# A change to a kernel

A Trainium2 kernel in raw Bass. Each change is traced through the code before it is run; then its result is given, and at the end why.

## The inputs

The reference program's inputs, by name, type and shape:

~~~text
x: float32 [3125, 128]
src: int32 [100000]
dst: int32 [100000]
edge_type_4: int32 [100000]
edge_weight: float32 [100000]
L0_gnn_W1w: float32 [128, 128]
L0_gnn_W1b: float32 [128]
L0_gnn_U1w: float32 [128, 128]
L0_gnn_U1b: float32 [128]
L0_gnn_W2w: float32 [128, 128]
L0_gnn_W2b: float32 [128]
L0_gnn_U2w: float32 [128, 128]
L0_gnn_U2b: float32 [128]
L0_gnn_W3w: float32 [128, 128]
L0_gnn_W3b: float32 [128]
L0_gnn_U3w: float32 [128, 128]
L0_gnn_U3b: float32 [128]
L0_gnn_bn_g: float32 [128]
L0_gnn_bn_b: float32 [128]
L0_gnn_m_w0: float32 [128, 128]
L0_gnn_m_b0: float32 [128]
L0_gnn_m_bng: float32 [128]
L0_gnn_m_bnb: float32 [128]
L0_gnn_m_w1: float32 [128, 128]
L0_gnn_m_b1: float32 [128]
L1_gnn_W: float32 [4, 128, 128]
L1_gnn_attn_src: float32 [4, 4, 32]
L1_gnn_attn_dst: float32 [4, 4, 32]
L1_gnn_bias: float32 [128]
L1_gnn_ln_gamma: float32 [128]
L1_gnn_ln_beta: float32 [128]
L2_gnn_q_w: float32 [128, 128]
L2_gnn_q_b: float32 [128]
L2_gnn_k_w: float32 [128, 128]
L2_gnn_v_w: float32 [128, 128]
L2_gnn_out_w: float32 [128, 128]
L2_gnn_out_b: float32 [128]
L2_gnn_g1: float32 [128]
L2_gnn_b1: float32 [128]
L2_gnn_lin1_w: float32 [512, 128]
L2_gnn_lin1_b: float32 [512]
L2_gnn_lin2_w: float32 [128, 512]
L2_gnn_lin2_b: float32 [128]
L2_gnn_g2: float32 [128]
L2_gnn_b2: float32 [128]
L3_gnn_Wm: float32 [257, 128]
L3_gnn_bm: float32 [128]
L3_gnn_W1: float32 [256, 128]
L3_gnn_b1: float32 [128]
L3_gnn_W2: float32 [128, 128]
L3_gnn_b2: float32 [128]
~~~

## The kernel

This version passes the check below. Parts that the changes do not touch are left out, as marked.

~~~python
from contextlib import ExitStack, contextmanager
import concourse.bass as bass
from concourse import mybir
F32 = mybir.dt.float32
F16 = mybir.dt.float16
BF16 = mybir.dt.bfloat16
I32 = mybir.dt.int32
ALU = mybir.AluOpType
ACT = mybir.ActivationFunctionType
AX = mybir.AxisListType
P = 128
N, D, E = 3125, 128, 100000
NB = -(-N // P)
NP = NB * P
TAIL = N - (NB - 1) * P
HALF = 14
BODY = 2 * HALF
TURNS = 28
T = BODY * TURNS
EP = P * T
LAST = E - (P - 1) * T
assert EP >= E and 0 < LAST <= T
# ... lines 23 to 25 left out
assert T == LOOPS * RING * HALF
# ... lines 27 to 31 left out
POOLED = BODY - PLACED
PAIRS = PLACED // 2
HOTS = 4
TABS = 4
SLOT = 132
HALF_N = N // 2
# ... lines 38 to 43 stand in the diff
H2, D2 = 8, 16
FF = 4
R1 = REL * D + 2 * RH
R2 = D + 2 * H2
HS = D + H1
# ... lines 49 to 65 left out
def spread(ap, axis, shape):
    return ap.unsqueeze(axis).broadcast_to(shape)
def hold(eng, sem, value):
    eng.wait_ge(sem, value)
    eng.nop(nofuse=True)
# ... lines 71 to 73 left out
    def sem(name):
        sems.append(nc.alloc_semaphore(f"{of}_{name}"))
        return sems[-1]
# ... lines 77 to 79 left out
def lanes(rows):
    return rows[0:EP, :].rearrange("(p t) f -> p t f", p=P)
def allocate(nc, ctx):
# ... lines 83 to 85 left out
    def dram(name, shape, dt=F32):
        return nc.dram_tensor(name, shape, dt, kind="Internal").ap()
    m.src = sb("src", [P, T + AHEAD], I32)
    m.src_rel = sb("src_rel", [P, T + AHEAD], I32)
    m.val = sb("val", [P, T])
    m.keep = sb("keep", [P, T + BODY])
    m.reset = sb("reset", [P, T + BODY])
# ... lines 93 to 102 left out
    m.ident = sb("ident", [P, P])
# ... lines 104 to 111 left out
    m.rows = sb("rows", [P, len(ROWS), D])
    m.w_rel = sb("w_rel", [P, REL, D])
    m.w3 = sb("w3", [P, 5, D])
    m.edge_w = sb("edge_w", [P, D])
    m.lane_end = sb("lane_end", [P, R1])
    m.order_w = sb("order_w", [P, 1])
    m.order_top = sb("order_top", [P, 1])
# ... lines 119 to 125 stand in the diff
    m.rows1 = dram("rows1", [EP + 1 + P, R1])
    m.rows2 = dram("rows2", [EP + 1 + P, R2])
    m.rows3 = dram("rows3", [EP + 1 + P, D])
    m.table1 = dram("table1", [NP * REL, HS])
    m.dst1 = dram("dst1", [NP, RH])
    m.query2 = dram("query2", [NP, D])
    m.table2 = dram("table2", [NP, 2 * D])
    m.table3 = dram("table3", [NP, D])
    return m
class Arena:
    def __init__(self, m):
        self.m, self.at = m, 0
    def __call__(self, *shape, dt=F32):
# ... lines 139 to 141 left out
        words = n if dt not in (BF16, F16) else -(-n // 2)
# ... lines 143 to 152 left out
def setup_phase(nc, m, I):
    with phase(nc, "setup_phase") as sem:
        A = Arena(m)
# ... lines 156 to 166 left out
        iota = A(P, dt=BF16)
# ... lines 168 to 174 left out
        deg, tot, incl, end1, tmp, ones_nb = (A(NB) for _ in range(6))
        count, firstf, whole = A(1), A(1), A(1)
        zeros = A(BODY * D)
# ... lines 178 to 184 stand in the diff
        const = sem("constants_made")
        l_dst, l_edge, l_x, l_prev = sem("dst_loaded"), sem("edges_loaded"), sem("x_loaded"), sem("prev_loaded")
# ... lines 187 to 190 left out
        hot_made = [sem(f"hot_made{h}") for h in range(2)]
# ... lines 192 to 195 left out
        l_src, srcf_made = sem("src_loaded"), sem("src_as_float")
        src_done, src_kept, src_stored = sem("src_turned"), sem("src_kept"), sem("src_stored")
        ids_made = sem("node_ids_made")
        ps = m.psum
        WGROUPS = SLOTS // 4
        (S_DSTF, S_LOI, S_HII, S_LO, S_HI, S_PREV) = range(1, 7)
        with nc.Block() as block:
            @block.gpsimd
            def _(eng):
                eng.memset(zeros, 0.0).then_inc(const, 1)
                eng.iota(iota_i, [[1, P]], base=0, channel_multiplier=0).then_inc(const, 1)
                eng.memset(nul, 0.0).then_inc(const, 1)
                eng.memset(m.ones[:, :], 1.0).then_inc(const, 1)
                eng.wait_ge(const, 4)
                eng.affine_select(out=m.ident[:, :], in_=m.ones[:, :], compare_op=ALU.is_equal, fill=0.0, base=0,
                                  pattern=[[-1, P]], channel_multiplier=1).then_inc(const, 1)
                eng.affine_select(out=m.lower[:, :], in_=m.ones[:, :], compare_op=ALU.is_gt, fill=0.0, base=0,
                                  pattern=[[-1, P]], channel_multiplier=1).then_inc(const, 1)
                eng.affine_select(out=m.tri[:, :], in_=m.ones[:, :], compare_op=ALU.is_ge, fill=0.0, base=0,
                                  pattern=[[1, P]], channel_multiplier=-1).then_inc(const, 1)
                eng.iota(spare_start, [[P, NB]], base=EP, channel_multiplier=1,
                         allow_small_or_imprecise_dtypes=True).then_inc(const, 1)
                eng.iota(m.spare[:, :], [[1, 1]], base=NP, channel_multiplier=1,
                         allow_small_or_imprecise_dtypes=True).then_inc(const, 1)
                eng.iota(spare_row, [[1, 1]], base=EP + 1, channel_multiplier=1,
                         allow_small_or_imprecise_dtypes=True).then_inc(const, 1)
                eng.iota(lane_base, [[1, 1]], base=-1, channel_multiplier=T,
                         allow_small_or_imprecise_dtypes=True).then_inc(const, 1)
# ... lines 224 to 232 stand in the diff
                eng.wait_ge(l_x, 32)
                eng.wait_ge(zeroed, 16 * ZEROS)
                eng.wait_ge(prep, S_START)
                for b in range(NB):
                    eng.indirect_dma_start(out=m.seg_rows[:, :],
                                           out_offset=bass.IndirectOffsetOnAxis(ap=m.start[:, b:b + 1], axis=0),
                                           in_=m.xN[:, b, :], in_offset=None).then_inc(scattered, 16)
                eng.wait_ge(scattered, 16 * NB)
            @block.sync
            def _(eng):
                eng.wait_ge(fixed, 6)
                for tile, name, s in ((dst, "dst", l_dst), (m.src[:, 0:T], "src", l_src),
                                      (typ, "edge_type_4", l_edge), (m.val[:, :], "edge_weight", l_edge)):
                    eng.dma_start(tile[0:112, :], I[name][0:112 * T].rearrange("(p t) -> p t", t=T)).then_inc(s, 16)
                    eng.dma_start(tile[112:127, :], I[name][112 * T:127 * T].rearrange("(p t) -> p t", t=T)).then_inc(s, 16)
                    eng.dma_start(tile[127:128, 0:LAST], I[name][127 * T:E].rearrange("(p t) -> p t", p=1)).then_inc(s, 16)
                eng.dma_start(prev_last[1:P, :], I["dst"][0:(P - 1) * T].rearrange("(p t) -> p t", t=T)[:, T - 1:T],
# ... lines 250 to 256 stand in the diff
                for rows, width in ((m.rows1, R1), (m.rows2, R2), (m.rows3, D)):
                    eng.dma_start(rows[EP + 1:EP + 1 + P, :], zeros[:, 0:width]).then_inc(zeroed, 16)
                eng.wait_ge(src_kept, 2)
                eng.dma_start(m.src_lanes[0:T, :].rearrange("(b p) l -> p b l", p=SRCB), turned_src[0:SRCB]).then_inc(src_stored, 16)
                eng.wait_ge(src_stored, 16)
            @block.scalar
            def _(eng):
# ... lines 264 to 267 left out
                eng.wait_ge(const, 1)
                eng.wait_ge(l_dst, 48)
                with eng.Fori(0, TURNS) as i:
                    eng.dma_start(lanes(m.seg_rows)[:, bass.ds(i * BODY, BODY), :].rearrange("p t f -> p (t f)"), zeros).then_inc(zeroed, 16)
# ... lines 272 to 274 left out
                for r, name in enumerate(ROWS):
                    eng.dma_start(m.rows[:, r, :], I[name].partition_broadcast(P)).then_inc(l_small, 16)
                eng.dma_start(m.w_rel[:, :, :], I["L1_gnn_W"].rearrange("r i o -> i r o")).then_inc(l_small, 16)
                for k, (name, at) in enumerate((("L3_gnn_Wm", 0), ("L3_gnn_Wm", D), ("L3_gnn_W1", 0), ("L3_gnn_W1", D), ("L3_gnn_W2", 0))):
                    eng.dma_start(m.w3[:, k, :], I[name][at:at + D, :]).then_inc(l_small, 16)
                eng.dma_start(m.edge_w[:, :], I["L3_gnn_Wm"][2 * D, :].partition_broadcast(P)).then_inc(l_small, 16)
# ... lines 281 to 286 stand in the diff
                                   ACT.Copy).then_inc(src_kept, 1)
                for g in range(WGROUPS):
                    eng.wait_ge(wt_done, g + 1)
                    eng.activation(m.wt[:, 4 * g:4 * g + 4, :], ps[:, g, :].rearrange("p (a b) -> p a b", b=P), ACT.Copy).then_inc(wt_kept, 1)
                for k, (c, w) in enumerate(CHUNKS):
                    eng.wait_ge(xt_done, k + 1)
                    eng.activation(m.xT[:, c:c + w], ps[:, k % 2, 0:w], ACT.Copy).then_inc(xt_kept, 1)
                eng.wait_ge(l_small, 16 * SMALL)
                eng.wait_ge(zeroed, 16 * ZEROS)
                for j in range(TABS):
                    eng.dma_start(m.tabs[j][0:NP, :].rearrange("(p r) f -> p (r f)", p=P), zeros[:, 0:NB * D]).then_inc(tabs_zeroed, 16)
# ... lines 298 to 304 stand in the diff
                with eng.Fori(0, TURNS) as i:
                    for h in range(2):
                        eng.wait_ge(hot_made[h], 2 * i + 2)
# ... lines 308 to 312 left out
                eng.wait_ge(prep, S_DEG)
                eng.matmul(ps[:, 6, 0:NB], m.tri[:, :], deg, start=True, stop=True)
# ... lines 315 to 323 stand in the diff
                for g in range(WGROUPS):
                    for k in range(4):
                        t = eng.transpose(ps[:, g, k * P:k * P + P], w_nat[:, 4 * g + k, :], m.ident[:, :])
                    t.then_inc(wt_done, 1)
                eng.wait_ge(l_x, 32)
                for k, (c, w) in enumerate(CHUNKS):
# ... lines 330 to 332 left out
                    for b in range(w // P):
                        t = eng.transpose(ps[:, k % 2, b * P:b * P + P], m.xN[:, c // P + b, :], m.ident[:, :])
                    t.then_inc(xt_done, 1)
            @block.vector
            def _(eng):
                eng.memset(dst[96:P, LAST:T], NP - 1).then_inc(fixed, 1)
                eng.memset(m.src[:, LAST:T + AHEAD], 0).then_inc(fixed, 1)
                eng.memset(typ[96:P, LAST:T], 0).then_inc(fixed, 1)
                eng.memset(m.val[96:P, LAST:T], 0.0).then_inc(fixed, 1)
# ... lines 342 to 346 left out
                eng.tensor_scalar(hi_i, dst, 7, None, ALU.logical_shift_right).then_inc(prep, 1)
                eng.wait_ge(prep, S_LOI)
# ... lines 349 to 355 stand in the diff
                eng.wait_ge(prep, S_PREV)
                with eng.Fori(0, TURNS) as i:
                    for h in range(2):
                        eng.wait_ge(hot_free[h], i + 1)
                        eng.tensor_tensor(hot_lo[h], spread(iota, 1, [P, HALF, P]),
                                          spread(lo[:, bass.ds(i * BODY + h * HALF, HALF)], 2, [P, HALF, P]), ALU.is_equal).then_inc(hot_made[h], 1)
                        eng.tensor_tensor(hot_hi[h], spread(iota[:, 0:NB], 1, [P, HALF, NB]),
                                          spread(hi[:, bass.ds(i * BODY + h * HALF, HALF)], 2, [P, HALF, NB]), ALU.is_equal).then_inc(hot_made[h], 1)
# ... lines 364 to 371 left out
                assert step(eng.tensor_copy(deg, ps[:, 7, 0:NB])) == S_DEG
# ... lines 373 to 410 left out
SRCB = 112
# ... lines 412 to 414 left out
ZEROS = TURNS + 6
# ... lines 416 to 423 left out
def layer0_edges(nc, m, I):
    with phase(nc, "layer0_edges") as sem:
        A = Arena(m)
        xr = [A(HALF, D) for _ in range(2)]
# ... lines 428 to 434 stand in the diff
        hot = [A(N + 1, dt=BF16)[:, 0:N] for _ in range(HOTS)]
        marks = A(3, BODY)
        old_marks = A(3, BODY)
        vals = A(BODY)
        keeps = A(BODY)
# ... lines 440 to 442 left out
        assert A.at <= ARENA - HALF_N - 1
        ps = m.psum
        sums = ps[:, 7, 0:GROUP * SLOT].rearrange("p (k c) -> p k c", c=SLOT)
        first = sem("lane_first_row")
        landed = [sem(f"x_rows_landed{h}") for h in range(2)]
        keys_in = [sem(f"keys_landed{h}") for h in range(2)]
        carried = sem("x_carried")
        staged = sem("marks_staged")
        vals_staged = sem("weights_staged")
        weighed = sem("x_weighed")
        high_made, rest_made = sem("high_parts"), sem("rests")
        mid_made, low_made = sem("middle_parts"), sem("low_parts")
        eq_made = sem("eq_made")
        hot_made = sem("one_hots_made")
        put = sem("columns_placed")
# ... lines 458 to 465 left out
        def rows_free(i, g):
            return i * POOLED + pooled(g) + len(grouped(g)) + TABS
        with nc.Block() as block:
            @block.sync
            def _(eng):
                def load(h, t):
                    eng.dma_start(xr[h], lanes(m.seg_rows)[:, t, :]).then_inc(landed[h], 16)
                def load_keys(h, t):
                    eng.dma_start(keys[h], m.src_lanes[t, :].rearrange("t l -> (t l)").partition_broadcast(P)).then_inc(keys_in[h], 16)
# ... lines 475 to 497 left out
            def _(eng):
                eng.indirect_dma_start(out=xr[1][:, HALF - 1, :], out_offset=None, in_=I["x"],
                                       in_offset=bass.IndirectOffsetOnAxis(ap=m.lane_first[:, 0:1], axis=0)).then_inc(first, 16)
# ... lines 501 to 517 left out
            def _(eng):
# ... lines 519 to 539 left out
                def rest(i, q):
                    eng.wait_ge(high_made, i * PAIRS + q + 1)
                    x = xp[q % PAIRS]
                    eng.tensor_tensor(x, x, high[q % PAIRS], ALU.subtract).then_inc(rest_made, 1)
                def lowest(i, q):
                    eng.wait_ge(mid_made, i * PAIRS + q + 1)
                    eng.tensor_tensor(low[q % PAIRS], xp[q % PAIRS], mid[q % PAIRS], ALU.subtract).then_inc(low_made, 1)
                def one_hot(i, n):
                    of, s = (old_marks, placed(n + GROUPS)) if n < 0 else (marks, placed(n))
                    eng.wait_ge(put, i * PLACED + n + 1 + PLACED - HOTS)
                    eng.tensor_scalar(hot[n % HOTS], m.node_ids, of[:, CENTRED, s:s + 1], None, ALU.is_equal).then_inc(hot_made, 1)
                def group(i, g, started):
                    h = g // PER_HALF
                    if g % PER_HALF == 0:
                        eng.wait_ge(landed[h], 16 * i + 16)
                    for s in grouped(g) + [placed(g)]:
                        j = s % HALF
                        prev = xr[h][:, j - 1, :] if j else xr[1 - h][:, HALF - 1, :]
                        eng.wait_ge(carried, i * BODY + s + 1)
                        eng.scalar_tensor_tensor(out=xr[h][:, j, :], in0=prev, scalar=keeps[:, s:s + 1], in1=xr[h][:, j, :],
                                                 op0=ALU.mult, op1=ALU.add).then_inc(carried, 1)
                    eng.wait_ge(keys_in[h], 16 * i + 16)
# ... lines 562 to 568 stand in the diff
                    if started or q >= 0:
                        if g % 2:
                            lowest(i, q)
                        else:
                            rest(i, q)
                    if started or g >= HOT_LAG:
                        one_hot(i, g - HOT_LAG)
                def turn(i, started):
                    eng.wait_ge(carried, i * BODY + 1)
                    if started:
                        hold(eng, ranked, (i * GROUPS - NAME_LAG) * 2 + 1)
                        hold(eng, hot_made, i * PLACED - HOT_LAG)
                        eng.tensor_copy(old_marks, marks).then_inc(staged, 1)
                    else:
                        eng.engine_nop().then_inc(staged, 1)
                    eng.wait_ge(staged, 5 * i + 1)
                    eng.tensor_copy(keeps, m.keep[:, bass.ds(i * BODY, BODY)]).then_inc(staged, 1)
                    eng.tensor_copy(marks[:, SRC, :], m.src[:, bass.ds(i * BODY, BODY)]).then_inc(staged, 1)
# ... lines 587 to 595 left out
                last = TURNS - 1
# ... lines 597 to 674 left out
TAB_TILES = 4
class Steps:
    def __init__(self, eng, sem, start=0):
        self.eng, self.sem, self.n = eng, sem, start
    def put(self, ins):
        ins.then_inc(self.sem, 1)
        self.n += 1
    def wait(self):
        self.eng.wait_ge(self.sem, self.n)
    def then(self, ins):
        self.put(ins)
        self.wait()
# ... lines 687 to 690 left out
        for late, stage in reversed(list(enumerate(stages))):
            if stage and 0 <= step - late < len(CHUNKS):
                stage(step - late)
def layer0_nodes(nc, m, I):
    with phase(nc, "layer0_nodes") as sem:
        A = Arena(m)
# ... lines 697 to 701 left out
        bias = A(3)
# ... lines 703 to 712 left out
        tab = [A(REL, HS) for _ in range(TAB_TILES)]
        ps = m.psum
# ... lines 715 to 743 left out
        stored = [sem(f"table_stored{k}") for k in range(TAB_TILES)]
        ed_stored, scattered = sem("dst_scores_stored"), sem("dst_scores_scattered")
        NCH = len(CHUNKS)
        with nc.Block() as block:
# ... lines 748 to 764 left out
            def _(eng):
                for b in range(NB):
                    eng.wait_ge(ed_made, b + 1)
                    eng.indirect_dma_start(out=m.seg_dst, out_offset=bass.IndirectOffsetOnAxis(ap=m.start[:, b:b + 1], axis=0),
                                           in_=ed[:, b, :], in_offset=None).then_inc(scattered, 16)
                eng.wait_ge(scattered, 16 * NB)
# ... lines 771 to 836 left out
            def _(eng):
# ... lines 838 to 869 left out
                def turned(k):
# ... lines 871 to 953 left out
class LoopSteps(Steps):
    def __init__(self, eng, sem, before):
        Steps.__init__(self, eng, sem)
        self.before = before
    def wait(self):
        self.eng.wait_ge(self.sem, self.before + self.n)
FLOOR = -1e28
COLS = HALF + 1
# ... lines 962 to 971 left out
    return eng.scalar_tensor_tensor(out=gap, in0=top, scalar=FLOOR, in1=e, op0=ALU.max, op1=ALU.subtract)
# ... lines 973 to 978 left out
def layer1_edges(nc, m, I):
    with phase(nc, "layer1_edges") as sem:
        A = Arena(m)
        states = A(2 * HALF * R1)
        rows = [states[:, h * HALF * R1:(h + 1) * HALF * R1].rearrange("p (t f) -> p t f", f=R1) for h in range(2)]
# ... lines 984 to 986 left out
        feat = [A(HALF, HS) for _ in range(RING - 1)]
        W = HALF * HS
# ... lines 989 to 999 left out
        resets = [A(RH * COLS + 1) for _ in range(2)]
        hot = [A(HALF, REL) for _ in range(2)]
        idx = [A(HALF, dt=I32) for _ in range(RING)]
# ... lines 1003 to 1006 left out
        scored, weighed, summed = sem("score_steps"), sem("weight_steps"), sem("sum_steps")
        exped, hot_made, masked, filled = sem("exponentials"), sem("relations_staged"), sem("features_apart"), sem("state_columns_filled")
        marks, kept = sem("resets_staged"), sem("keeps_staged")
        staged = [sem(f"indices_staged{k}") for k in range(RING)]
        landed = [sem(f"features_landed{k}") for k in range(RING)]
        stored, rows_free = sem("states_stored"), sem("states_free")
        def nth(i, k):
            return i * RING + k
        def half(i, k):
            return (i + k // RING, k % RING)
# ... lines 1017 to 1028 left out
            def _(eng):
                for c in range(2):
                    eng.dma_start(ed_all[:, c * T // 2:(c + 1) * T // 2, :], lanes(m.seg_dst)[:, c * T // 2:(c + 1) * T // 2, :]).then_inc(ed_in[c], 16)
                with eng.Fori(0, LOOPS) as i:
                    for k in range(RING):
                        hold(eng, summed, sums_before(i, k) + SUMS1)
                        hold(eng, filled, 2 * nth(i, k) + 4)
                        eng.dma_start(lanes(m.rows1)[:, edges(i, k), :], rows[k % 2]).then_inc(stored, 16)
                        hold(eng, stored, 16 * RING * i + 16 * k + 16)
                        eng.nop().then_inc(rows_free, 1)
            @block.gpsimd
            def _(eng):
                eng.indirect_dma_start(out=ed_first, out_offset=None, in_=m.dst1,
                                       in_offset=bass.IndirectOffsetOnAxis(ap=m.lane_first[:, 0:1], axis=0)).then_inc(ed_first_in, 16)
                with eng.Fori(0, LOOPS) as i:
                    for k in range(RING):
                        hold(eng, staged[k], i + 1)
                        hold(eng, masked, masked_before(i, k) - (RING - 1) * MASKED1)
                        hold(eng, weighed, weighed_before(i, k) - (RING - 1) * WEIGHED1)
                        for j in range(HALF):
                            eng.indirect_dma_start(out=feat[k][:, j, :], out_offset=None, in_=m.table1,
                                                   in_offset=bass.IndirectOffsetOnAxis(ap=idx[k][:, j:j + 1], axis=0)).then_inc(landed[k], 16)
# ... lines 1051 to 1196 left out
def carry_sums(nc, m, states, chunks, heads):
    with phase(nc, f"carry_sums_{heads}") as sem:
        A = Arena(m)
        W, C, H, DH = chunks * P, chunks, heads, P // heads
        R = W + 2 * C * H
# ... lines 1202 to 1204 left out
        add = [A(2, P) for _ in range(C)]
        row = A(R)
        new_max = A(C * H)
        dm = A(2, C * H)
        part = A(W + C * H)
        ps = m.psum
        row_in, fixed = sem("first_rows_landed"), sem("first_rows_fixed")
        vec = sem("vector_steps")
        wide_made, turned = sem("states_spread"), sem("states_turned")
# ... lines 1214 to 1221 left out
            def _(eng):
                eng.indirect_dma_start(out=row, out_offset=None, in_=states,
                                       in_offset=bass.IndirectOffsetOnAxis(ap=m.first_end[:, 0:1], axis=0)).then_inc(row_in, 16)
                eng.wait_ge(merged, 1)
                eng.indirect_dma_start(out=states, out_offset=bass.IndirectOffsetOnAxis(ap=m.first_fix[:, 0:1], axis=0),
                                       in_=row, in_offset=None).then_inc(fixed, 16)
                eng.wait_ge(fixed, 16)
            @block.tensor
            def _(eng):
                for c in range(C):
                    eng.wait_ge(wide_made, c + 1)
                    for k in range(3):
                        t = eng.transpose(ps[:, c, k * P:(k + 1) * P], wide[c][:, k, :], m.ident[:, :])
                    t.then_inc(turned, 1)
                for c in range(C):
                    eng.wait_ge(run_made, c + 1)
                    for k in range(3):
                        t = eng.transpose(ps[:, 4 + c, k * P:(k + 1) * P], run[c][:, k, 0:P], m.ident[:, :])
                    t.then_inc(back, 1)
            @block.scalar
            def _(eng):
                for c in range(C):
                    eng.wait_ge(exps_of, c + 1)
                    eng.activation(ex[c], ex[c], ACT.Exp).then_inc(exped, 1)
                eng.wait_ge(merge_of, 1)
                eng.activation(dm, dm, ACT.Exp).then_inc(merge_exp, 1)
# ... lines 1248 to 1303 left out
        A = Arena(m)
# ... lines 1305 to 1314 left out
        ps = m.psum
# ... lines 1316 to 1330 left out
        stored = [sem(f"keys_values_stored{k}") for k in range(2)]
# ... lines 1332 to 1334 left out
            def _(eng):
                for k in range(NCH):
                    for b in range(*blocks(k)):
                        eng.indirect_dma_start(out=st[:, b, :], out_offset=None, in_=m.rows1,
                                               in_offset=bass.IndirectOffsetOnAxis(ap=m.end[:, b:b + 1], axis=0)).then_inc(state_in[k], 16)
                for b in range(NB):
                    eng.wait_ge(q_made, b // 4 + 1)
                    eng.indirect_dma_start(out=m.seg_rows, out_offset=bass.IndirectOffsetOnAxis(ap=m.start[:, b:b + 1], axis=0),
                                           in_=q2[:, b, :], in_offset=None).then_inc(scattered, 16)
                eng.wait_ge(scattered, 16 * NB)
            @block.sync
            def _(eng):
                for k in range(NCH):
                    b0, b1 = blocks(k)
                    eng.wait_ge(kv_made, 2 * k + 2)
                    eng.dma_start(m.table2.rearrange("(b p) f -> p b f", p=P)[:, b0:b1, :], kv[k % 2][:, 0:b1 - b0, :]).then_inc(stored[k % 2], 16)
                eng.wait_ge(q_made, NCH)
                eng.dma_start(m.query2.rearrange("(b p) f -> p b f", p=P), q2[:, :, :]).then_inc(q_stored, 16)
                eng.wait_ge(q_stored, 16)
                for k in range(2):
                    eng.wait_ge(stored[k], 16 * len(range(k, NCH, 2)))
# ... lines 1356 to 1465 left out
def layer2_edges(nc, m, I):
    with phase(nc, "layer2_edges") as sem:
        A = Arena(m)
        kv = [A(HALF, 2 * D) for _ in range(RING)]
        q = [A(HALF, D) for _ in range(RING)]
        rows = [A(HALF, R2) for _ in range(2)]
# ... lines 1472 to 1479 left out
        resets = [A(H2 * COLS + 1) for _ in range(2)]
        idx = [A(HALF, dt=I32) for _ in range(RING)]
# ... lines 1482 to 1487 left out
        marks, kept = sem("resets_staged"), sem("keeps_staged")
        staged = [sem(f"indices_staged{k}") for k in range(RING)]
        landed = [sem(f"keys_values_landed{k}") for k in range(RING)]
        free = [sem(f"keys_values_used{k}") for k in range(RING)]
        stored, rows_free = sem("states_stored"), sem("states_free")
# ... lines 1493 to 1500 left out
        with nc.Block() as block:
# ... lines 1502 to 1520 left out
            def _(eng):
                eng.indirect_dma_start(out=q[RING - 1][:, HALF - 1, :], out_offset=None, in_=m.query2,
                                       in_offset=bass.IndirectOffsetOnAxis(ap=m.lane_first[:, 0:1], axis=0)).then_inc(q_first, 16)
                with eng.Fori(0, LOOPS) as i:
                    for k in range(RING):
                        hold(eng, staged[k], i + 1)
                        hold(eng, free[k], i + 1)
                        for j in range(HALF):
                            eng.indirect_dma_start(out=kv[k][:, j, :], out_offset=None, in_=m.table2,
                                                   in_offset=bass.IndirectOffsetOnAxis(ap=idx[k][:, j:j + 1], axis=0)).then_inc(landed[k], 16)
# ... lines 1531 to 1556 left out
            def _(eng):
# ... lines 1558 to 1571 left out
                def half(i, k):
                    return (i + k // RING, k % RING)
# ... lines 1574 to 1591 left out
                def add_up(i, k, scores=True, carries=True):
                    v = LoopSteps(eng, summed, sums_before(i, k))
                    h = k % 2
                    row, before = rows[h], rows[1 - h][:, HALF - 1, :]
# ... lines 1596 to 1627 left out
def layer2_nodes(nc, m, I):
    with phase(nc, "layer2_nodes") as sem:
        A = Arena(m)
# ... lines 1631 to 1647 left out
        ps = m.psum
# ... lines 1649 to 1668 left out
        stored = [sem(f"table_stored{k}") for k in range(2)]
        with nc.Block() as block:
            @block.gpsimd
            def _(eng):
                for k in range(NCH):
                    for b in range(*blocks(k)):
                        eng.indirect_dma_start(out=st[:, b, :], out_offset=None, in_=m.rows2,
                                               in_offset=bass.IndirectOffsetOnAxis(ap=m.end[:, b:b + 1], axis=0)).then_inc(state_in[k], 16)
            @block.sync
            def _(eng):
                for k in range(NCH):
                    b0, b1 = blocks(k)
                    eng.dma_start(q[:, b0:b1, :], m.query2.rearrange("(b p) f -> p b f", p=P)[:, b0:b1, :]).then_inc(own_in[k], 16)
                    eng.dma_start(kvn[:, b0:b1, :], m.table2.rearrange("(b p) f -> p b f", p=P)[:, b0:b1, :]).then_inc(own_in[k], 16)
                for k, (at, n) in enumerate(CHUNKS):
                    eng.wait_ge(t_made, k + 1)
                    eng.dma_start(m.table3.rearrange("(b p) f -> p b f", p=P)[:, at // P:(at + n) // P, :], out2(out, k, n)).then_inc(stored[k % 2], 16)
                for k in range(2):
                    eng.wait_ge(stored[k], 16 * len(range(k, NCH, 2)))
# ... lines 1688 to 1747 left out
            def _(eng):
# ... lines 1749 to 1777 left out
                def turned(k):
# ... lines 1779 to 1789 left out
            def _(eng):
# ... lines 1791 to 1856 left out
                def outputs(k):
# ... lines 1858 to 1863 left out
                    v.wait()
                    for b in range(b0, b1):
                        v.put(eng.bn_aggr(mv_n[:, b, :], st_n[:, b, :]))
                    v.wait()
                    eng.engine_nop().then_inc(varn, 1)
                def norm_behind(k):
# ... lines 1870 to 1872 left out
                    for b in range(b0, b1):
                        v.put(eng.tensor_scalar(m.xN[:, b, :], y[:, b, :], mv_n[:, b, 0:1], sd_n[:, b:b + 1], ALU.subtract, ALU.mult))
                    v.wait()
                    eng.engine_nop().then_inc(x_made, 1)
# ... lines 1877 to 1954 stand in the diff
        A = Arena(m)
        lane_max = A(P + 1)
        row = A(D)
# ... lines 1958 to 1964 left out
        ps = m.psum
        def r(name):
            return m.rows[:, ROWS.index(name), :]
# ... lines 1968 to 1975 left out
        with nc.Block() as block:
            @block.gpsimd
            def _(eng):
                eng.indirect_dma_start(out=row, out_offset=None, in_=m.rows3,
                                       in_offset=bass.IndirectOffsetOnAxis(ap=m.first_end[:, 0:1], axis=0)).then_inc(row_in, 16)
                eng.wait_ge(merged, 1)
                eng.indirect_dma_start(out=m.rows3, out_offset=bass.IndirectOffsetOnAxis(ap=m.first_fix[:, 0:1], axis=0),
                                       in_=row, in_offset=None).then_inc(fixed, 16)
                eng.wait_ge(fixed, 16)
                for k in range(NCH):
                    for b in range(*blocks(k)):
                        eng.indirect_dma_start(out=agg[:, b, :], out_offset=None, in_=m.rows3,
                                               in_offset=bass.IndirectOffsetOnAxis(ap=m.end[:, b:b + 1], axis=0)).then_inc(agg_in[k], 16)
            @block.sync
            def _(eng):
                for k in range(NCH):
                    b0, b1 = blocks(k)
                    eng.wait_ge(x_made, k + 1)
                    if b1 < NB:
                        eng.dma_start(result[b0 * P:b1 * P, :].rearrange("(b p) f -> p b f", p=P), m.xN[:, b0:b1, :]).then_inc(out_done, 16)
                    else:
                        eng.dma_start(result[b0 * P:N, :], m.xN[0:TAIL, b0, :]).then_inc(out_done, 16)
                eng.wait_ge(out_done, 16 * NCH)
# ... lines 1999 to 2032 left out
            def _(eng):
                b1 = COLUMNS.index("L3_gnn_b1")
                def turned(k):
# ... lines 2036 to 2042 left out
                def root(k):
                    first, last = blocks(k)
# ... lines 2045 to 2119 left out
    arrays, I, outs = {}, {}, []
# ... lines 2121 to 2123 left out
        I[name] = nc.dram_tensor(f"in_{name}_dram", a.shape, _mybir.dt.from_np(a.dtype), kind="ExternalInput").ap()
# ... lines 2125 to 2131 left out
~~~

## The check

Each version is built for the chip and then run in the instruction-level simulator with its race detector on. The run must end, and the outputs must be finite and agree with the reference within bounds. A version can fail by a data race, a semaphore race, a deadlock, NaN or inf, wrong values, a read of memory that it has not written, or a refusal by the build. The simulator fills memory that was never written with NaN and refuses most reads of bytes that still belong to an earlier tile.

## Change 1, to the kernel above

~~~diff
--- before.py
+++ after.py
@@ -38,6 +38,8 @@
 DEEP = 4
 NAME_LAG, HOT_LAG, PLACE_LAG = 2, 3, 4
 SRC, CENTRED, TO_SPARE = range(3)
+FOUND = 5
+BATCH = FOUND * P
 assert PLACED % HOTS == 0 and GROUPS % DEEP == 0 and POOLED % TABS == 0 and sum(SIZES) + PER_HALF == HALF and N == 2 * HALF_N + 1
 REL, H1, D1 = 4, 4, 32
 RH = REL * H1
@@ -119,7 +121,7 @@
     m.arena = sb("arena", [P, ARENA])
     m.psum = ctx.enter_context(nc.psum_tensor("psum", [P, 8, 512], F32))
     m.node_ids = m.arena[:, ARENA - HALF_N - 1:ARENA].bitcast(F16)[:, 0:N]
-    m.src_lanes = dram("src_lanes", [T, P])
+    m.src_lanes = dram("src_lanes", [T, P], F16)
     m.seg_rows = dram("seg_rows", [EP + NP, D])
     m.seg_dst = dram("seg_dst", [EP + NP, RH])
     m.tabs = [dram(f"tab{j}", [NP + P, D]) for j in range(TABS)]
@@ -178,7 +180,9 @@
         neutral = A(R1 + D)
         w_nat = A(SLOTS, P)
         srcf = A(T)
-        turned_src = A(T // SRCB, P)
+        src_c = A(T)
+        centre = A(1)
+        turned_src = A(T // SRCB, P, dt=F16)
         order_i = A(2, dt=I32)
         ids = A(N)
         fixed = sem("fixed_parts_set")
@@ -224,9 +228,10 @@
                 eng.memset(m.eps[:, :], EPS).then_inc(const, 1)
                 eng.memset(ones_nb, 1.0).then_inc(const, 1)
                 eng.memset(neutral[:, 0:R1], 0.0).then_inc(const, 1)
+                eng.memset(centre, float(-HALF_N)).then_inc(const, 1)
                 eng.iota(order_i[:, 0:1], [[1, 1]], base=127 + 63, channel_multiplier=-1).then_inc(const, 1)
                 eng.iota(order_i[:, 1:2], [[1, 1]], base=127 - 63, channel_multiplier=1).then_inc(const, 1)
-                eng.wait_ge(const, 16)
+                eng.wait_ge(const, 17)
                 eng.memset(neutral[:, R1 - RH:R1 + D], -BIG).then_inc(const, 1)
                 eng.iota(ids, [[1, N]], base=-HALF_N, channel_multiplier=0,
                          allow_small_or_imprecise_dtypes=True).then_inc(ids_made, 1)
@@ -250,7 +255,7 @@
                               allow_slow_non_contiguous=True).then_inc(l_prev, 16)
                 eng.dma_start(m.xN[:, 0:NB - 1, :], I["x"][0:(NB - 1) * P, :].rearrange("(b p) f -> p b f", p=P)).then_inc(l_x, 16)
                 eng.dma_start(m.xN[0:TAIL, NB - 1, :], I["x"][(NB - 1) * P:N, :]).then_inc(l_x, 16)
-                eng.wait_ge(const, 17)
+                eng.wait_ge(const, 18)
                 eng.dma_start(m.rows1[EP:EP + 1, :], neutral[0:1, 0:R1]).then_inc(zeroed, 16)
                 eng.dma_start(m.rows2[EP:EP + 1, :], neutral[0:1, R1 - RH - D - H2:R1 - RH + H2]).then_inc(zeroed, 16)
                 eng.dma_start(m.rows3[EP:EP + 1, :], neutral[0:1, R1:R1 + D]).then_inc(zeroed, 16)
@@ -281,6 +286,8 @@
                 eng.wait_ge(l_src, 48)
                 eng.wait_ge(fixed, 6)
                 eng.activation(srcf, m.src[:, 0:T], ACT.Copy).then_inc(srcf_made, 1)
+                eng.wait_ge(const, 18)
+                eng.activation(src_c, m.src[:, 0:T], ACT.Identity, bias=centre).then_inc(srcf_made, 1)
                 eng.wait_ge(src_done, 1)
                 for k, n in enumerate((4, T // SRCB - 4)):
                     eng.activation(turned_src[0:SRCB, 4 * k:4 * k + n, :], ps[0:SRCB, 3 + k, 0:n * P].rearrange("p (a b) -> p a b", b=P),
@@ -298,7 +305,7 @@
                 eng.wait_ge(tabs_zeroed, 16 * TABS)
             @block.tensor
             def _(eng):
-                eng.wait_ge(const, 17)
+                eng.wait_ge(const, 18)
                 eng.matmul(ps[:, 7, 0:NB], nul, nul[:, 0:NB], start=True, stop=False)
                 for h in range(2):
                     eng.nop().then_inc(hot_free[h], 1)
@@ -315,9 +322,9 @@
                 eng.matmul(ps[:, 6, 64:64 + NB], m.ones[:, :], deg, start=True, stop=True).then_inc(cum_done, 1)
                 eng.wait_ge(prep, S_WHOLE)
                 eng.matmul(ps[:, 5, 0:P], whole.broadcast_to([P, P]), m.ident[:, :], start=True, stop=True).then_inc(whole_done, 1)
-                eng.wait_ge(srcf_made, 1)
+                eng.wait_ge(srcf_made, 2)
                 for b in range(T // SRCB):
-                    t = eng.transpose(ps[0:SRCB, 3 + b // 4, (b % 4) * P:(b % 4) * P + P], srcf[:, b * SRCB:(b + 1) * SRCB], m.ident[:, :])
+                    t = eng.transpose(ps[0:SRCB, 3 + b // 4, (b % 4) * P:(b % 4) * P + P], src_c[:, b * SRCB:(b + 1) * SRCB], m.ident[:, :])
                 t.then_inc(src_done, 1)
                 eng.wait_ge(src_kept, 2)
                 eng.wait_ge(l_w, 16 * (len(TRANSPOSED) + 2))
@@ -349,7 +356,7 @@
                 eng.tensor_copy(lo, lo_i).then_inc(prep, 1)
                 eng.wait_ge(prep, S_HII)
                 eng.tensor_copy(hi, hi_i).then_inc(prep, 1)
-                eng.wait_ge(const, 17)
+                eng.wait_ge(const, 18)
                 eng.tensor_scalar(m.order_w[:, :].bitcast(I32), order_i[:, 0:1], 23, None, ALU.logical_shift_left)
                 eng.tensor_scalar(m.order_top[:, :].bitcast(I32), order_i[:, 1:2], 23, None, ALU.logical_shift_left)
                 eng.tensor_copy(iota, iota_i).then_inc(prep, 1)
@@ -428,7 +435,7 @@
         xv = [A(GROUP, SLOT) for _ in range(DEEP)]
         xp = [A(2, D) for _ in range(PAIRS)]
         high, mid, low = ([A(2, D, dt=BF16) for _ in range(PAIRS)] for _ in range(3))
-        keys = [A(HALF, P) for _ in range(2)]
+        keys = [A(HALF, P, dt=F16) for _ in range(2)]
         eq = [A(GROUP, P) for _ in range(DEEP)]
         rows = [A(GROUP, SLOT) for _ in range(GROUPS)]
         idx = [A(GROUP, dt=I32) for _ in range(GROUPS)]
@@ -562,7 +569,7 @@
                     eng.wait_ge(summed, i * GROUPS + g + 1)
                     at, k = grouped(g)[0], len(grouped(g))
                     eng.tensor_tensor(eq[g % DEEP][:, 0:k, :], keys[h][:, at % HALF:at % HALF + k, :],
-                                      spread(marks[:, SRC, at:at + k], 2, [P, k, P]), ALU.is_equal).then_inc(eq_made, 1)
+                                      spread(marks[:, CENTRED, at:at + k], 2, [P, k, P]), ALU.is_equal).then_inc(eq_made, 1)
                     if started or g >= NAME_LAG:
                         name_rows(i, g - NAME_LAG)
                     q = g // 2 - 1
@@ -1877,78 +1884,172 @@
                 in_turns((outputs, None, norm_behind))
 def out2(out, k, n):
     return out[:, k % 2, 0:n // P, :]
-PER_TURN3 = 2 * 2 * HALF + 3
 def layer3_edges(nc, m, I):
     with phase(nc, "layer3_edges") as sem:
         A = Arena(m)
         feat = [A(HALF, D) for _ in range(2)]
+        msg = A(HALF, D)
         rows = [A(HALF, D) for _ in range(2)]
+        tab = A(NB, D)
+        parts = [A(NB, D, dt=BF16) for _ in range(3)]
+        keys = A(BATCH, dt=F16)
+        hot = [A(BATCH, dt=BF16) for _ in range(NB)]
+        turned_rows = A(BATCH)
         resets, vals = A(BODY), A(BODY)
         idx = [A(HALF, dt=I32) for _ in range(2)]
+        block_ids = A(NB)
+        ps = m.psum
+        found = ps[:, 0:2, :].rearrange("p a c -> p (a c)")[:, 0:BATCH]
+        rows_found = ps[:, 2:4, :].rearrange("p a (k f) -> p (a k) f", f=D)[:, 0:FOUND, :]
+        CHOPS = [(c, min(512, BATCH - c)) for c in range(0, BATCH, 512)]
         begun = sem("states_begun")
-        steps = sem("edge_steps")
+        ids_made = sem("block_ids_made")
+        tab_in = [sem(f"table_landed{k}") for k in range(2)]
+        high_made, rest_made, mid_made, low_made = sem("high_parts"), sem("rests"), sem("middle_parts"), sem("low_parts")
+        keys_in, hot_made, hot_used = sem("keys_landed"), sem("one_hots_made"), sem("one_hots_used")
+        evicted, turned = sem("rows_evicted"), sem("rows_turned")
+        marked = sem("marks_staged")
+        weighed, scanned = sem("messages_made"), sem("maxima_made")
         staged = [sem(f"indices_staged{h}") for h in range(2)]
         landed = [sem(f"rows_landed{h}") for h in range(2)]
-        free = [sem(f"rows_used{h}") for h in range(2)]
         stored = [sem(f"states_stored{h}") for h in range(2)]
-        rows_free = [sem(f"states_free{h}") for h in range(2)]
+        TAB_HALF = [(0, NB // 2), (NB // 2, NB)]
         with nc.Block() as block:
             @block.sync
             def _(eng):
-                with eng.Fori(0, TURNS) as i:
+                for k, (a, b) in enumerate(TAB_HALF):
+                    eng.dma_start(tab[:, a:b, :], m.table3.rearrange("(b p) f -> p b f", p=P)[:, a:b, :]).then_inc(tab_in[k], 16)
+                def load_keys(t):
+                    eng.dma_start(keys, m.src_lanes[t, :].rearrange("t l -> (t l)").partition_broadcast(P)).then_inc(keys_in, 16)
+                def store(i, h):
+                    hold(eng, scanned, i * BODY + (h + 1) * HALF + 1)
+                    eng.dma_start(lanes(m.rows3)[:, bass.ds(i * BODY + h * HALF, HALF), :], rows[h]).then_inc(stored[h], 16)
+                load_keys(bass.ds(BODY + BODY - FOUND, FOUND))
+                for h in range(2):
+                    store(0, h)
+                with eng.Fori(1, TURNS - 1) as i:
+                    hold(eng, hot_made, i * NB)
+                    load_keys(bass.ds(i * BODY + 2 * BODY - FOUND, FOUND))
                     for h in range(2):
-                        hold(eng, steps, i * PER_TURN3 + 3 + (h + 1) * 2 * HALF)
-                        eng.dma_start(lanes(m.rows3)[:, bass.ds(i * BODY + h * HALF, HALF), :], rows[h]).then_inc(stored[h], 16)
-                        hold(eng, stored[h], 16 * i + 16)
-                        eng.nop().then_inc(rows_free[h], 1)
+                        store(i, h)
+                for h in range(2):
+                    store(TURNS - 1, h)
+                for h in range(2):
+                    eng.wait_ge(stored[h], 16 * TURNS)
             @block.gpsimd
             def _(eng):
-                with eng.Fori(0, TURNS) as i:
-                    for h in range(2):
-                        hold(eng, staged[h], i + 1)
-                        hold(eng, free[h], i + 1)
-                        for j in range(HALF):
-                            eng.indirect_dma_start(out=feat[h][:, j, :], out_offset=None, in_=m.table3,
-                                                   in_offset=bass.IndirectOffsetOnAxis(ap=idx[h][:, j:j + 1], axis=0)).then_inc(landed[h], 16)
+                eng.iota(block_ids, [[P, NB]], base=-HALF_N, channel_multiplier=1,
+                         allow_small_or_imprecise_dtypes=True).then_inc(ids_made, 1)
+                def gather(i, h, n):
+                    hold(eng, staged[h], i + 1)
+                    for j in range(n):
+                        eng.indirect_dma_start(out=feat[h][:, j, :], out_offset=None, in_=m.table3,
+                                               in_offset=bass.IndirectOffsetOnAxis(ap=idx[h][:, j:j + 1], axis=0)).then_inc(landed[h], 16)
+                for h in range(2):
+                    gather(0, h, HALF)
+                with eng.Fori(1, TURNS) as i:
+                    hold(eng, weighed, i * BODY - HALF)
+                    gather(i, 0, HALF)
+                    hold(eng, weighed, i * BODY)
+                    gather(i, 1, HALF - FOUND)
             @block.scalar
             def _(eng):
                 for h in range(2):
                     eng.activation(idx[h], m.src[:, h * HALF:(h + 1) * HALF], ACT.Copy).then_inc(staged[h], 1)
-                with eng.Fori(0, TURNS) as i:
-                    for h in range(2):
-                        hold(eng, landed[h], 16 * HALF * (i + 1))
-                        eng.activation(idx[h], m.src[:, bass.ds(i * BODY + BODY + h * HALF, HALF)], ACT.Copy).then_inc(staged[h], 1)
+                for k, (a, b) in enumerate(TAB_HALF):
+                    eng.wait_ge(tab_in[k], 16)
+                    eng.activation(parts[0][:, a:b, :], tab[:, a:b, :], ACT.Copy).then_inc(high_made, 1)
+                for k, (a, b) in enumerate(TAB_HALF):
+                    eng.wait_ge(rest_made, k + 1)
+                    eng.activation(parts[1][:, a:b, :], tab[:, a:b, :], ACT.Copy).then_inc(mid_made, 1)
+                def stage(i, h, before):
+                    hold(eng, landed[h], 16 * before)
+                    eng.activation(idx[h], m.src[:, bass.ds(i * BODY + BODY + h * HALF, HALF)], ACT.Copy).then_inc(staged[h], 1)
+                stage(0, 0, HALF)
+                stage(0, 1, HALF)
+                with eng.Fori(1, TURNS) as i:
+                    stage(i, 0, i * HALF + HALF)
+                    eng.wait_ge(hot_used, i * NB + NB)
+                    eng.wait_ge(turned, i)
+                    eng.activation(turned_rows, found, ACT.Copy).then_inc(evicted, 1)
+                    stage(i, 1, i * (HALF - FOUND) + HALF)
+            @block.tensor
+            def _(eng):
+                eng.wait_ge(low_made, 2)
+                eng.nop().then_inc(turned, 1)
+                eng.nop().then_inc(hot_used, NB)
+                with eng.Fori(1, TURNS) as i:
+                    for b in range(NB):
+                        eng.wait_ge(hot_made, i * NB - NB + b + 1)
+                        for p, part in enumerate(parts):
+                            for c, w in CHOPS:
+                                t = eng.matmul(found[:, c:c + w], part[:, b, :], hot[b][:, c:c + w], start=(b == 0 and p == 0),
+                                               stop=(b == NB - 1 and p == 2))
+                        t.then_inc(hot_used, 1)
+                    eng.wait_ge(evicted, i)
+                    eng.wait_ge(weighed, i * BODY)
+                    for k in range(FOUND):
+                        t = eng.transpose(rows_found[:, k, :], turned_rows[:, k * P:(k + 1) * P], m.ident[:, :])
+                    t.then_inc(turned, 1)
             @block.vector
             def _(eng):
-                for h in range(2):
-                    eng.engine_nop().then_inc(free[h], 1)
-                    eng.engine_nop().then_inc(rows_free[h], 1)
                 f = Steps(eng, begun)
                 f.then(eng.memset(rows[1][:, HALF - 1, :], -BIG))
-                eng.engine_nop().then_inc(steps, 1)
-                with eng.Fori(0, TURNS) as i:
-                    v = LoopSteps(eng, steps, i * PER_TURN3 + 1)
-                    v.wait()
+                eng.engine_nop().then_inc(weighed, 1)
+                eng.engine_nop().then_inc(scanned, 1)
+                eng.wait_ge(scanned, 1)
+                def split():
+                    for k, (a, b) in enumerate(TAB_HALF):
+                        eng.wait_ge(high_made, k + 1)
+                        eng.tensor_tensor(tab[:, a:b, :], tab[:, a:b, :], parts[0][:, a:b, :], ALU.subtract).then_inc(rest_made, 1)
+                    for k, (a, b) in enumerate(TAB_HALF):
+                        eng.wait_ge(mid_made, k + 1)
+                        eng.tensor_tensor(parts[2][:, a:b, :], tab[:, a:b, :], parts[1][:, a:b, :], ALU.subtract).then_inc(low_made, 1)
+                def one_hot(k, b):
+                    eng.wait_ge(keys_in, 16 * k)
+                    eng.wait_ge(hot_used, k * NB - NB + b + 1)
+                    eng.tensor_scalar(hot[b], keys, block_ids[:, b:b + 1], None, ALU.is_equal).then_inc(hot_made, 1)
+                def stage(i):
+                    eng.wait_ge(scanned, i * BODY + 1)
                     eng.nop(nofuse=True)
-                    v.put(eng.tensor_copy(resets, m.reset[:, bass.ds(i * BODY, BODY)]))
-                    v.put(eng.tensor_copy(vals, m.val[:, bass.ds(i * BODY, BODY)]))
-                    v.wait()
-                    for h in range(2):
-                        eng.wait_ge(landed[h], 16 * HALF * (i + 1))
-                        for j in range(HALF):
-                            s = h * HALF + j
-                            v.put(eng.scalar_tensor_tensor(out=feat[h][:, j, :], in0=m.edge_w[:, :], scalar=vals[:, s:s + 1],
-                                                           in1=feat[h][:, j, :], op0=ALU.mult, op1=ALU.add))
-                        v.wait()
-                        eng.wait_ge(rows_free[h], i + 1)
-                        for j in range(HALF):
-                            s = h * HALF + j
-                            v.then(eng.scalar_tensor_tensor(out=rows[h][:, j, :], in0=rows[h][:, j - 1, :] if j else rows[1 - h][:, HALF - 1, :],
-                                                            scalar=resets[:, s:s + 1], in1=feat[h][:, j, :], op0=ALU.add, op1=ALU.max))
-                        assert v.n == 2 + (h + 1) * 2 * HALF
-                        eng.nop(nofuse=True).then_inc(free[h], 1)
-                    v.put(eng.engine_nop())
-                eng.wait_ge(steps, TURNS * PER_TURN3 + 1)
+                    eng.tensor_copy(resets, m.reset[:, bass.ds(i * BODY, BODY)]).then_inc(marked, 1)
+                    eng.tensor_copy(vals, m.val[:, bass.ds(i * BODY, BODY)]).then_inc(marked, 1)
+                    eng.wait_ge(marked, 2 * i + 2)
+                def half(i, h, n, before, hots):
+                    eng.wait_ge(landed[h], 16 * before)
+                    eng.wait_ge(scanned, i * BODY + h * HALF + 1)
+                    for j in range(HALF):
+                        s = h * HALF + j
+                        if j == n:
+                            eng.wait_ge(turned, i + 1)
+                        row = feat[h][:, j, :] if j < n else rows_found[:, j - n, :]
+                        eng.scalar_tensor_tensor(out=msg[:, j, :], in0=m.edge_w[:, :], scalar=vals[:, s:s + 1],
+                                                 in1=row, op0=ALU.mult, op1=ALU.add).then_inc(weighed, 1)
+                        if j < len(hots):
+                            one_hot(*hots[j])
+                    eng.wait_ge(weighed, i * BODY + (h + 1) * HALF + 1)
+                    for j in range(HALF):
+                        s = h * HALF + j
+                        eng.wait_ge(scanned, i * BODY + s + 1)
+                        if j == 0 and not (isinstance(i, int) and i == 0):
+                            eng.wait_ge(stored[h], 16 * i)
+                        eng.scalar_tensor_tensor(out=rows[h][:, j, :], in0=rows[h][:, j - 1, :] if j else rows[1 - h][:, HALF - 1, :],
+                                                 scalar=resets[:, s:s + 1], in1=msg[:, j, :], op0=ALU.add, op1=ALU.max).then_inc(scanned, 1)
+                EARLY = HALF - 1
+                stage(0)
+                half(0, 0, HALF, HALF, [])
+                split()
+                eng.wait_ge(ids_made, 1)
+                half(0, 1, HALF, HALF, [(1, b) for b in range(EARLY)])
+                with eng.Fori(1, TURNS - 1) as i:
+                    stage(i)
+                    half(i, 0, HALF, i * HALF + HALF, [(i, b) for b in range(EARLY, NB)])
+                    half(i, 1, HALF - FOUND, i * (HALF - FOUND) + HALF, [(i + 1, b) for b in range(EARLY)])
+                last = TURNS - 1
+                stage(last)
+                half(last, 0, HALF, last * HALF + HALF, [(last, b) for b in range(EARLY, NB)])
+                half(last, 1, HALF - FOUND, last * (HALF - FOUND) + HALF, [])
+                eng.wait_ge(scanned, TURNS * BODY + 1)
                 f.then(eng.tensor_copy(m.lane_end[:, 0:D], rows[1][:, HALF - 1, :]))
 def layer3_nodes(nc, m, I, result):
     with phase(nc, "layer3_nodes") as sem:
~~~

### Trace

1. Hunks in order.
 - New FOUND=5, BATCH=640.
 - `src_lanes` becomes F16 in DRAM.
 - Setup gains `src_c` and `centre`, and `turned_src` becomes F16.
 - A memset of `centre` is added on gpsimd, and waits on `const` move 16→17 and 17→18 (sync, tensor, vector, new one on scalar).
 - Scalar makes `src_c` with Identity and bias, and `srcf_made` reaches 2. The transposes read `src_c`.
 - layer0: `keys` are F16 and the compare uses `marks[:, CENTRED]`.
 - layer3_edges is rewritten. For turns 1..27, 5 of 28 edges come from one-hot matmuls (PSUM banks 0-1), an eviction and transposes (banks 2-3). The other 23 are gathered. The new semaphores include `weighed`, `scanned`, `hot_made`, `hot_used`, `evicted`, `turned` and `keys_in`. `free` and `rows_free` are gone.

2. Setup counts. One more `const` increment stands before the wait for 17, and the later -BIG memset makes 18. Scalar waits for 18, which covers `centre` before the bias read. Each wait on `const` for 16 or 17 moves by one.

3. Setup types. Ids run 0..3199 and HALF_N is 1562, so centred values lie within -1562..1638, below 2048 and exact in F16. Both sides of the DMA from `turned_src` and into `keys` are F16, so nothing casts. The F16 write goes from PSUM to SBUF, where the 4-byte PSUM write rule does not apply.

4. layer0 compare. `keys` now hold centred sources, and `marks[:, CENTRED]` is the centred form that `one_hot` compares with node ids. The line that writes CENTRED, and its order against group 0, is left out. Nothing printed shows a fault.

5. layer3 split. Vector waits `high_made` k+1, subtracts into `tab` and bumps `rest_made`. Scalar waits for that and writes `parts[1]`. Vector waits `mid_made` and writes `parts[2]`. PE waits `low_made` 2. Each write has a wait before its reader.

6. Keys. The first load takes columns 51..55, which are turn 1's last five (28+23). In loop i the start is 28i+51, turn i+1's last five. Loop i=1 holds `hot_made` ≥ 25 before overwriting `keys`. Turn 1's hots are 13 in `half(0,1)` (j 0..12) and 12 in `half(1,0)`, in all 25. `one_hot(2,b)` waits `keys_in` ≥ 32. The last load is i=26 for turn 27. Single-buffer reuse is closed by `hold(eng, hot_made, i * NB)`.

7. Hot tiles. `one_hot(1,b)` needs `hot_used` ≥ b+1, met by the nop's 25. `one_hot(2,0)` needs 26, which is PE's turn 1 matmul group b=0. PE turn i waits `hot_made` 25(i-1)+b+1. Is an increment of 25 on a nop accepted? The Trainium skill says compute semaphores increment by 1, but no printed refusal concerns a nop, so this remains a modest risk.

8. PSUM. Chops are 512 and 128 columns in banks 0 and 1, each with its own start at b=0, p=0, so no first matmul clears the other group. Scalar's eviction waits `hot_used` 25i+25, and PE waits `evicted` i before it goes on to the next turn. `turned_rows` is rewritten after `turned` ≥ i. These close.

9. Transposes over `rows_found`. PE waits `weighed` ≥ 28i. `weighed` begins at 1 from `engine_nop`, so 28i means only 28i-1 messages done, and the last message of turn i-1 reads slot 4. Is it unordered? PE has first waited `hot_made` 25i. Hots 13..24 of turn i are issued in `half(i,0)`, after vector passed `wait_ge(weighed, ...)` at 28i+1. That orders it, so the short count does no harm here.

10. Gathers into `feat[0]`. The line is `hold(eng, weighed, i * BODY - HALF)` before `gather(i, 0, HALF)`. `half(i-1,0)` ends with 28(i-1)+14 = 28i-14 messages done, at which `weighed` is 28i-13. The wait for 28i-14 passes with message j=13 still to finish.
 - i=1: threshold 14, while all of half 0 gives 15. Another path exists: `staged[0]` ≥ 2 comes from scalar's `stage(0,0)`, which stands after its waits for `rest_made`. Vector makes those in `split()`, after waiting `weighed` 15. Ordered.
 - i=2: threshold 42, and `half(1,0)`'s last message raises it to 43. `staged[0]` ≥ 3 comes from `stage(1,0)`, which waits `landed[0]` ≥ 448. That is the landing of the gathers, not vector's reading. Scalar's earlier steps are `stage(0,0)` and `stage(0,1)`, neither waiting for turn 1's messages.
 
 So the read `in1=feat[0][:, 13, :]` by vector and the write `out=feat[0][:, 13, :]` by the gather of turn 2 have no ordering. The same recurs to i=27. The other 13 columns are covered.

11. Could gpsimd's order help? Thirteen gathers are issued before the one for j=13, which gives time in practice. That is no edge from vector to the DMA: none of them waits on message 13. The old code had `free[h]` incremented after all messages were waited for, and that wait is gone.

12. Gathers into `feat[1]`. Threshold 28i; columns 0..8 in turn i-1 were read when `weighed` was 28(i-1)+14+9+1 = 28i-4. For turn 0 all 14 were read, but turn 1 writes only 0..8. Closed.

13. Index tiles. `stage(i,0)` waits 16(14i+14), and `stage(i,1)` waits 16(9i+14). Both equal all gathers issued so far. Closed.

14. `msg`, rows and marks. Messages wait `scanned` 28i+14h+1 before overwriting `msg`. Stores wait for all 14 scans, and the first scan waits `stored[h]` 16i. `stage` waits `scanned` 28i+1 before writing `resets` and `vals`. Closed.

15. Deadlock over turn 1. Vector `half(1,0)` makes hots 13..24, PE finishes, scalar evicts, PE transposes with `weighed` ≥ 28 already reached, and `turned` becomes 2. `half(1,1)` at j=9 waits for 2. Its earlier hots need `keys_in` 32 and `hot_used` 26..34, both reachable. No cycle.

16. Values. `block_ids` is 128b+p-1562, matching `tab[p,b]`. The matmul gives features × edges, and the transpose gives lanes × features. Three BF16 parts carry the fp32 row. Table rows beyond 3124 are stored in full blocks, but their finiteness rests on lines left out. Arena use is about 26,000 words; the limit is not printed.

17. Weighing. The one firm fault is the count short by one before the `feat[0]` gather, from i=2 on: an unordered vector read and DMA write of column 13. A race detector working from ordering should report it. One that only watches overlap in time could miss it, since thirteen gathers go first. The nop increment of 25 ranks lower. The expected outcome is a data race.

Verdict before the run: it fails with a data race (chance of passing: 27 in 100).

### Result

The version failed with a data race.

~~~text
RaceCondition: Single-core race (core 0)
WRITE(arena) without proper synchronization with prior op READ(arena) which is DVE instruction #6859, but this WRITE is only synchronized with DVE instructions through #6858. The current op is SDMA packets on SWDGE queue 0 (qPoolDynamic) engines 0,1,2,3,4,5,6,7,8,9,10,11,12,13,14,15 (#2328 on engine 0).
Prior Instruction I-10470 : DVE TensorScalarPtr out=[dt.float32@arena_set+5248:[[35040, 128], [1, 128]]] in=[dt.float32@edge_w_set:[[128, 128], [1, 128]], dt.float32@arena_set+25961:[[35040, 128], [1, 1]], dt.float32@arena_set+1664:[[35040, 128], [1, 128]]] op0=AluOpType.mult reverse0=False op1=AluOpType.add reverse1=False apply_transpose=False is_tensor_scalar_addr=False is_scalar_tensor_tensor=True is_tensor_tensor_scan=False negate_second_output=False  update:S[layer3_edges_messages_made]++1
Current Instruction I-9869 :  PL DMACopy out=[dt.float32@arena_set+1664:[[35040, 128], [1, 128]]] in=[dt.float32@table3_set:[[128, 3200], [1, 128]], dt.int32@arena_set+25989:[[35040, 128], [1, 1]], R[Pool_last_index_9867]] queue=qPoolDynamic mode=Copy oob_is_err=True cce_op=AluOpType.bypass single_packet=False ant_dge_precooked=False  update:S[layer3_edges_rows_landed0]+=16
~~~

## Trying a fix

Step 10 found this fault. Offset 1664 is 13 * 128, column 13 of feat[0], read by DVE #6859; the gather's wait for i * BODY - HALF reaches only #6858, because weighed starts at 1. The two i * BODY waits omit the same 1, though steps 9 and 12 show them covered.

~~~diff
--- before.py
+++ after.py
@@ -1949,7 +1949,7 @@
                     gather(0, h, HALF)
                 with eng.Fori(1, TURNS) as i:
-                    hold(eng, weighed, i * BODY - HALF)
+                    hold(eng, weighed, i * BODY - HALF + 1)
                     gather(i, 0, HALF)
-                    hold(eng, weighed, i * BODY)
+                    hold(eng, weighed, i * BODY + 1)
                     gather(i, 1, HALF - FOUND)
             @block.scalar
@@ -1988,5 +1988,5 @@
                         t.then_inc(hot_used, 1)
                     eng.wait_ge(evicted, i)
-                    eng.wait_ge(weighed, i * BODY)
+                    eng.wait_ge(weighed, i * BODY + 1)
                     for k in range(FOUND):
                         t = eng.transpose(rows_found[:, k, :], turned_rows[:, k * P:(k + 1) * P], m.ident[:, :])
~~~

The wait for 28i - 13 includes message 13 of the previous turn, so the gather follows every read of feat[0]. The counts 28i + 1 are reached when turn i - 1 ends, which depends on no gather or transpose of turn i, so no cycle arises. No space changes. What remains is a fault behind the first: the CENTRED comparison, whose values had not been judged when the race stopped the run. Chance of passing: 86 in 100.

The patched version passed the check.

The pass confirms that the raised count before `gather(i, 0, HALF)` closes the reported race; the patched version was not run on a chip. The patch cures it. The other two changed waits close no race: by steps 9 and 12 they were already sufficient, and no run tested any of the three changes alone. The one before `gather(i, 1, HALF - FOUND)` is now stricter than needed, since it also covers the previous turn's last message. The one-hot path stays whole.

## Why change 1 failed

The rule, from the message and the code: the last reader must be ordered before a DMA overwrites its bytes, here by a semaphore wait or a chain of them. Before the change, `hold(eng, free[h], i + 1)` did so, as `free[h]` began at 1 and rose once in each turn after the half's messages.

On a chip the order is missing too, as the Trainium skill calls engines independent. Thirteen gathers go first, so actual corruption looks improbable; not run.

The trace in hindsight. The trace's verdict was right, by the real cause. Step 10 decided it, and its exemption of turn 1 holds. Step 11 rightly found no edge in issue order.

One number is false. Step 3 says "-1562..1638"; 3199-1562 is 1637, still exact in F16.

Step 7's doubt about a nop increment of 25 closes for build and simulator, since the patched version keeps it; the chip is not run. Step 16's unprinted limit is eased by the message's 35040-word arena against 26029 words used. Steps 4 and 16 rested partly on left-out lines (the writer of CENTRED, finiteness of padded rows); the patched version's result supports both in the simulator.

To carry over. When a buffer-free semaphore is replaced by thresholds on a running count that starts at 1, add that start to each threshold that alone must cover the last finished step it names. Then check that the last reader of each overwritten column is included wherever no other chain of waits orders it.
